# Reordering the last attention group's tail and the start of the MoE preparation across the Pool, Scalar, Vector and Tensor engine programs

A Trainium2 kernel in raw Bass, reviewed for correctness before it was run.

## The reference

~~~python
import numpy as np
import jax
import jax.numpy as jnp
def _softmax(x, axis=-1):
    return jax.nn.softmax(x, axis=axis)
def _gelu(x):
    return jax.nn.gelu(x, approximate=True)
def _silu(x):
    return jax.nn.silu(x)
def _sigmoid(x):
    return jax.nn.sigmoid(x)
def _layernorm(x, axis=-1, eps=1e-05):
    m = jnp.mean(x, axis=axis, keepdims=True)
    v = jnp.var(x, axis=axis, keepdims=True)
    return (x - m) / jnp.sqrt(v + eps)
def _scatter_add(tgt, idx, src, axis=0):
    return tgt.at[idx].add(src)
def _segment_sum(src, seg, n):
    return jax.ops.segment_sum(src, seg, n)
kernel_name = 'mk_sandwich_d1_jaxref_r8_128839'
def setup_inputs(seed: int=0):
    np.random.seed(seed)
    _w = jnp.asarray
    def _L0_attn_setup():
        import jax, jax.numpy as jnp
        import numpy as np
        INFTY_APPROX = 1e+30
        ROTARY_BASE = 10000.0
        ATTN_SCALE = 1.0 / 128.0
        def rope(x):
            T, D = (x.shape[-2], x.shape[-1])
            half = D // 2
            pos = jnp.arange(T, dtype=jnp.float32)[:, None]
            freqs = jnp.power(ROTARY_BASE, -jnp.arange(half, dtype=jnp.float32) / half)[None, :]
            rad = pos * freqs
            cos = jnp.cos(rad).astype(x.dtype)
            sin = jnp.sin(rad).astype(x.dtype)
            even, odd = jnp.split(x, 2, axis=-1)
            r_even = even * cos - odd * sin
            r_odd = even * sin + odd * cos
            return jnp.concatenate([r_even, r_odd], axis=-1)
        key = jax.random.key(seed)
        ks = jax.random.split(key, 5)
        B, T, M, H, D = (2, 256, 256, 16, 128)
        stddev = M ** (-0.5)
        return {'x': jax.random.normal(ks[0], (B, T, M), dtype=jnp.float32), 'wq': stddev * jax.random.normal(ks[1], (M, H, D), dtype=jnp.float32), 'wk': stddev * jax.random.normal(ks[2], (M, H, D), dtype=jnp.float32), 'wv': stddev * jax.random.normal(ks[3], (M, H, D), dtype=jnp.float32), 'wo': stddev * jax.random.normal(ks[4], (H, D, M), dtype=jnp.float32)}
    _L0_attn_in = _L0_attn_setup()
    def _L0_ffn_setup():
        import jax, jax.numpy as jnp
        import numpy as np
        ALPHA = 1.702
        LIMIT = 7.0
        TOP_K = 4
        B, S, H = (1, 128, 256)
        E, D = (16, 256)
        key = jax.random.key(seed)
        ks = jax.random.split(key, 7)
        s = 0.02
        return {'hidden_states': jax.random.normal(ks[0], (B, S, H), dtype=jnp.float32), 'router_weight': jax.random.normal(ks[1], (E, H), dtype=jnp.float32) * s, 'router_bias': jax.random.normal(ks[2], (E,), dtype=jnp.float32) * s, 'gate_up_proj': jax.random.normal(ks[3], (E, H, 2 * D), dtype=jnp.float32) * s, 'gate_up_proj_bias': jax.random.normal(ks[4], (E, 2 * D), dtype=jnp.float32) * s, 'down_proj': jax.random.normal(ks[5], (E, D, H), dtype=jnp.float32) * s, 'down_proj_bias': jax.random.normal(ks[6], (E, H), dtype=jnp.float32) * s}
    _L0_ffn_in = _L0_ffn_setup()
    _d = {'L0_attn_x': _L0_attn_in['x'], 'L0_attn_wq': _L0_attn_in['wq'], 'L0_attn_wk': _L0_attn_in['wk'], 'L0_attn_wv': _L0_attn_in['wv'], 'L0_attn_wo': _L0_attn_in['wo'], 'L0_ffn_router_weight': _L0_ffn_in['router_weight'], 'L0_ffn_router_bias': _L0_ffn_in['router_bias'], 'L0_ffn_gate_up_proj': _L0_ffn_in['gate_up_proj'], 'L0_ffn_gate_up_proj_bias': _L0_ffn_in['gate_up_proj_bias'], 'L0_ffn_down_proj': _L0_ffn_in['down_proj'], 'L0_ffn_down_proj_bias': _L0_ffn_in['down_proj_bias']}
    _x0 = _d['L0_attn_x']
    _d['L0_attn_x'] = jax.random.normal(jax.random.fold_in(jax.random.key(seed), 1), (4, 256, 256), dtype=_x0.dtype)
    del _x0
    return _d
def reference(L0_attn_x, L0_attn_wq, L0_attn_wk, L0_attn_wv, L0_attn_wo, L0_ffn_router_weight, L0_ffn_router_bias, L0_ffn_gate_up_proj, L0_ffn_gate_up_proj_bias, L0_ffn_down_proj, L0_ffn_down_proj_bias):
    def _L0_attn_ref(x, wq, wk, wv, wo):
        import jax, jax.numpy as jnp
        import numpy as np
        INFTY_APPROX = 1e+30
        ROTARY_BASE = 10000.0
        ATTN_SCALE = 1.0 / 128.0
        def rope(x):
            T, D = (x.shape[-2], x.shape[-1])
            half = D // 2
            pos = jnp.arange(T, dtype=jnp.float32)[:, None]
            freqs = jnp.power(ROTARY_BASE, -jnp.arange(half, dtype=jnp.float32) / half)[None, :]
            rad = pos * freqs
            cos = jnp.cos(rad).astype(x.dtype)
            sin = jnp.sin(rad).astype(x.dtype)
            even, odd = jnp.split(x, 2, axis=-1)
            r_even = even * cos - odd * sin
            r_odd = even * sin + odd * cos
            return jnp.concatenate([r_even, r_odd], axis=-1)
        T = x.shape[1]
        q = jnp.einsum('bim,mhd->bhid', x, wq)
        k = jnp.einsum('bim,mhd->bhid', x, wk)
        v = jnp.einsum('bim,mhd->bhid', x, wv)
        q = rope(q)
        k = rope(k)
        mult = jnp.asarray(ATTN_SCALE ** 0.5, dtype=x.dtype)
        s = jnp.einsum('bhid,bhjd->bhij', q * mult, k * mult)
        i = jnp.arange(T)[:, None]
        j = jnp.arange(T)[None, :]
        mask = jnp.less(i, j).astype(s.dtype)[None, None, :, :]
        s = s - jnp.asarray(INFTY_APPROX, dtype=s.dtype) * mask
        p = jax.nn.softmax(s, axis=-1)
        o = jnp.einsum('bhij,bhjd->bhid', p, v)
        r = jnp.einsum('bhid,hdm->bim', o, wo)
        return r
    def _L0_ffn_ref(hidden_states, router_weight, router_bias, gate_up_proj, gate_up_proj_bias, down_proj, down_proj_bias):
        import jax, jax.numpy as jnp
        import numpy as np
        ALPHA = 1.702
        LIMIT = 7.0
        TOP_K = 4
        B, S, H = (1, 128, 256)
        E, D = (16, 256)
        batch, seq, hdim = hidden_states.shape
        x = hidden_states.reshape(-1, hdim)
        T = x.shape[0]
        logits = x @ router_weight.T + router_bias
        top_val, top_idx = jax.lax.top_k(logits, TOP_K)
        top_val = jax.nn.softmax(top_val, axis=-1)
        router_scores = jnp.zeros_like(logits).at[jnp.arange(T)[:, None], top_idx].set(top_val)
        gate_up = jnp.einsum('th,ehd->etd', x, gate_up_proj) + gate_up_proj_bias[:, None, :]
        gate = gate_up[..., ::2]
        up = gate_up[..., 1::2]
        gate = jnp.minimum(gate, LIMIT)
        up = jnp.clip(up, -LIMIT, LIMIT)
        glu = gate * jax.nn.sigmoid(gate * ALPHA)
        out = jnp.einsum('etd,edh->eth', (up + 1.0) * glu, down_proj) + down_proj_bias[:, None, :]
        out = out * router_scores.T[:, :, None]
        out = out.sum(axis=0)
        return out.reshape(batch, seq, hdim)
    x = L0_attn_x
    x = x + _layernorm(_L0_attn_ref(_layernorm(x, axis=-1), L0_attn_wq, L0_attn_wk, L0_attn_wv, L0_attn_wo), axis=-1)
    x = x + _layernorm(_L0_ffn_ref(_layernorm(x, axis=-1), L0_ffn_router_weight, L0_ffn_router_bias, L0_ffn_gate_up_proj, L0_ffn_gate_up_proj_bias, L0_ffn_down_proj, L0_ffn_down_proj_bias), axis=-1)
    return x
_drawn_inputs = setup_inputs
def setup_inputs(seed=0):
    import zlib
    import numpy as np
    out = dict(_drawn_inputs(seed))
    spreads = {}
    factors = {}
    for name, (base, spread) in spreads.items():
        noise = np.random.default_rng([zlib.crc32(name.encode()), seed]).standard_normal(out[name].shape)
        drawn = base * np.exp(spread * noise) if base else spread * noise
        out[name] = jnp.asarray(drawn.astype(out[name].dtype))
    for name, factor in factors.items():
        out[name] = (out[name] * factor).astype(out[name].dtype)
    return out
~~~

## The kernel before

This version passed the check below.

Parts that the change does not touch are left out, as marked.

~~~python
from contextlib import ExitStack
import numpy as np
import concourse.bass as bass
from concourse import mybir
F32 = mybir.dt.float32
F32R = mybir.dt.float32r
ALU = mybir.AluOpType
ACT = mybir.ActivationFunctionType
AX_X = mybir.AxisListType.X
P = 128
B, T, M = 4, 256, 256
H, D = 16, 128
E, DF, TOP = 16, 256, 4
N = B * T
KM = M // P
TILES = N // P
HALF = N // 2
GROUPS = H // 2
PAIRS = 2 * B
QK_CHUNKS = 8
LEAD = 4
EPS = 1e-5
NEG = -1e30
ALPHA, LIMIT = 1.702, 7.0
SENTINEL = -3.0e38
FILL = 3.0e38
# ... lines 27 to 30 left out
def block_kernel(nc, x_d, wq_d, wk_d, wv_d, wo_d, rw_d, rb_d, gu_d, gub_d, dn_d, dnb_d,
                 rope_cos_d, rope_sin_d, mask_d, ident_d, out_d):
    ctx = ExitStack()
    with ctx:
        def sb(name, shape, dt=F32):
            return ctx.enter_context(nc.sbuf_tensor(name, shape, dt))
        def sem(name):
            return ctx.enter_context(nc.semaphore(name))
# ... lines 39 to 65 left out
        V = sb("V", [P, B, 2, 2 * D])
# ... lines 67 to 108 left out
        bank = [ctx.enter_context(nc.psum_tensor(f"bank{i}", [P, 512], F32)) for i in range(8)]
# ... lines 110 to 114 left out
        XT_BANKS = [bank[i] for i in (2, 3, 4, 6, 0, 1, 4, 5)]
# ... lines 116 to 188 left out
        def step_rc(e, q):
            return (q % 2, q // 2) if halves_first(e) else (q // 2, q % 2)
        NORMS = ([("x", u) for u in range(4)] + [("a", 0), ("a", 1), ("b", 0), ("b", 1), ("a", 2), ("a", 3), ("b", 2), ("b", 3)]
                 + [("moe", u) for u in range(4)])
        APPLIED = [n for n in NORMS if n[0] != "a"]
        V_CHUNK = {2: (0, 2), 3: (0, 3), 6: (1, 0), 7: (1, 1)}
# ... lines 195 to 203 left out
        def _(sp):
# ... lines 205 to 229 left out
            sp.dma_start(dnb[:, :], dnb_d).then_inc(dma_small, 16)
            with sp.Fori(1, GROUPS) as g:
                sp.wait_ge(pool_qk[0], g)
                load_qk(0, g)
# ... lines 234 to 254 left out
        def _(pool):
# ... lines 256 to 258 left out
            pool.wait_ge(pool_const, 1)
            def power(kind, u):
                n = NORMS.index((kind, u))
                cols = slice(2 * n, 2 * n + 2)
                pool.wait_ge(dve_var, n + 1)
                pool.tensor_tensor(rstd[:, cols], var_eps[:, cols], minus_half[:, :], ALU.pow).then_inc(pool_rstd, 1)
                pool.wait_ge(pool_rstd, n + 1)
                pool.tensor_tensor(shift[:, cols], minus_mean[:, cols], rstd[:, cols], ALU.mult).then_inc(pool_shift, 1)
            def low(out, raw, high, ready, n, done):
                pool.wait_ge(ready, n)
                pool.tensor_tensor(out, raw, high.bitcast(F32), ALU.subtract).then_inc(done, 1)
            def low_qk(a, g):
                low(qk_l[a][:, :, :, :], raw_qk[a][:, :, :, :], qk_h[a][:, :, :, :], act_qk[a], g + 1, pool_qk[a])
            def low_v(g):
                low(wv_l[:, :, :], raw_v[:, :, :], wv_h[:, :, :], act_wv, g + 1, pool_v)
            def low_o(a, g):
                low(wo_l[a][:, :], raw_o[a][:, :], wo_h[a][:, :], act_wo[a], g + 1, pool_o[a])
            def times_sine(n, w):
                pool.wait_ge(act_swap, n + 1)
                v = by_sin[:, w, :].rearrange("p (b t) -> p b t", b=2)
                pool.tensor_tensor(v, v, rope_sin[:, :].unsqueeze(1).broadcast_to([P, 2, T]), ALU.mult).then_inc(pool_sin, 1)
            def slot(g, p, last):
                if not (last and p >= QK_CHUNKS - LEAD):
                    times_sine(QK_CHUNKS * g + p + LEAD, p % 2)
                if p == 1:
                    low_o(1, g)
                if not last:
                    if p == 2:
                        low_qk(0, g + 1)
                    if p == 4:
                        low_qk(1, g + 1)
                    if p == 5:
                        low_v(g + 1)
                    if p == 7:
                        low_o(0, g + 1)
            power("x", 0)
            power("x", 1)
            low_qk(0, 0)
            power("x", 2)
            low_qk(1, 0)
            power("x", 3)
            pool.wait_ge(dma_rope, 32)
            for n in range(LEAD):
                times_sine(n, n % 2)
                if n == 1:
                    low_v(0)
            low_o(0, 0)
            with pool.Fori(0, GROUPS - 1) as g:
                for p in range(PAIRS):
                    slot(g, p, False)
            for p in range(PAIRS):
                slot(GROUPS - 1, p, True)
            def gu_view(r):
                return raw_gu[:, :, :].rearrange("p k (d s) -> p k s d", s=2)[:, :, :, r * P:(r + 1) * P]
            def low_gu(r, e):
                low(gu_l[r][:, :, :, :], gu_view(r), gu_h[r][:, :, :, :], act_gu[r], e + 1, pool_gu[r])
            def low_dn(e):
                low(dn_l[:, :, :], raw_dn[:, :, :], dn_h[:, :, :], act_dn, e + 1, pool_dn)
            low_gu(0, 0)
            low_gu(1, 0)
            for kind, u in NORMS[4:12]:
                power(kind, u)
                if (kind, u) == ("a", 1):
                    low_dn(0)
            def low_act(e, q):
                r, c = step_rc(e, q)
                pool.wait_ge(act_act, 4 * e + q + 1)
                pool.tensor_tensor(actT_l[:, r, c * HALF:(c + 1) * HALF], act[:, q % 2, :],
                                   actT_h[:, r, c * HALF:(c + 1) * HALF].bitcast(F32),
                                   ALU.subtract).then_inc(pool_act, 1)
            def expert(e):
                low_gu(1, e)
                low_gu(0, e + 1)
                low_act(e, 0)
                low_act(e, 1)
                low_dn(e)
                low_act(e, 2)
                low_act(e, 3)
            for q in range(4):
                if q == 2:
                    low_gu(0, 1)
                low_act(0, q)
            with pool.Fori(1, E - 1) as e:
                expert(e)
            low_gu(1, E - 1)
            low_act(E - 1, 0)
            low_act(E - 1, 1)
            low_dn(E - 1)
            low_act(E - 1, 2)
            for u in range(4):
                power("moe", u)
        @block.scalar
        def _(sc):
            def copy(out, in_):
                return sc.activation(out, in_, ACT.Copy)
            def high_qk(a, g, free=True):
                sc.wait_ge(dma_qk[a], 32 * g + 32)
                if free:
                    sc.wait_ge(pe_qk, QK_CHUNKS * g - 2 + 2 * a)
                copy(qk_h[a][:, :, :, :], raw_qk[a][:, :, :, :]).then_inc(act_qk[a], 1)
            def high_v(g, free=True):
                sc.wait_ge(dma_v, 16 * g + 16)
                if free:
                    sc.wait_ge(pe_v, 4 * g)
                copy(wv_h[:, :, :], raw_v[:, :, :]).then_inc(act_wv, 1)
            def high_o(a, g, free=True):
                sc.wait_ge(dma_o[a], 16 * g + 16)
                if free:
                    sc.wait_ge(pe_r, PAIRS * g - (0 if a else 2))
                copy(wo_h[a][:, :], raw_o[a][:, :]).then_inc(act_wo[a], 1)
            def swap(n, w):
                sc.wait_ge(dve_cos, n + 1)
                sc.wait_ge(dve_rope, n - 1) if not (isinstance(n, int) and n < 2) else None
                copy(by_sin[0:64, w, :], ps_qk[w][64:128, :])
                copy(by_sin[64:128, w, :], ps_qk[w][0:64, :]).then_inc(act_swap, 1)
            def softmax_exp(g, p):
                k = PAIRS * g + p
                sc.wait_ge(dve_max, k + 1)
                if not (isinstance(k, int) and k < 2):
# ... lines 378 to 394 left out
            def probT_out(g, p):
                sc.wait_ge(pe_pT, PAIRS * g + p + 1)
                copy(probT[:, :], ps_pT[:, 0:P + T]).then_inc(act_pT, 1)
            def slot(g, p, first, last):
                if not (first and p == 0):
                    oT_high(g - (p == 0), (p - 1) % PAIRS)
                if not (last and p == PAIRS - 1):
                    softmax_exp(g + (p == PAIRS - 1), (p + 1) % PAIRS)
                probT_out(g, p)
                if not (last and p >= QK_CHUNKS - LEAD):
                    swap(QK_CHUNKS * g + p + LEAD, p % 2)
                if p in V_CHUNK and not (last and V_CHUNK[p][0]):
                    dg, b = V_CHUNK[p]
                    free = None if first and not dg else PAIRS * (g + dg - 1) + 4 * (b // 2) + 2 + b % 2 + 1
                    values(4 * (g + dg) + b, b, free)
                if p == 1:
                    high_o(1, g, not first)
                if not last:
                    if p == 2:
                        high_qk(0, g + 1)
# ... lines 415 to 418 left out
                    if p == 7:
                        high_o(0, g + 1)
            def normalise(kind, u, out, src):
                n = NORMS.index((kind, u))
                sc.wait_ge(pool_shift, n + 1)
                for i in range(2):
# ... lines 425 to 428 left out
                n = NORMS.index(("a", u))
                sc.wait_ge(pool_shift, n + 1)
                for i in range(2):
                    m = sc.activation(x[:, 2 * u + i, :], x[:, 2 * u + i, :], ACT.Identity, bias=shift[:, 2 * n + i:2 * n + i + 1])
                m.then_inc(act_x, 1)
            def xT_high(n, bank_of):
                sc.wait_ge(pe_xT, n + 1)
                c = (n % 4) * T
                copy(xT_h[:, :, c:c + T], bank_of[:, :].rearrange("p (k t) -> p k t", k=KM)).then_inc(act_xT, 1)
            normalise("x", 0, xn, x)
            high_qk(0, 0, False)
            normalise("x", 1, xn, x)
            xT_high(0, XT_BANKS[0])
            xT_high(1, XT_BANKS[1])
            high_qk(1, 0, False)
            normalise("x", 2, xn, x)
            swap(0, 0)
            normalise("x", 3, xn, x)
            swap(1, 1)
            high_v(0, False)
            xT_high(2, XT_BANKS[2])
            swap(2, 0)
            xT_high(3, XT_BANKS[3])
            swap(3, 1)
            high_o(0, 0, False)
            values(0, 0, None)
            softmax_exp(0, 0)
            values(1, 1, None)
            for p in range(PAIRS):
                slot(0, p, True, False)
            with sc.Fori(1, GROUPS - 1) as g:
                for p in range(PAIRS):
                    slot(g, p, False, False)
            def gu_view(r):
                return raw_gu[:, :, :].rearrange("p k (d s) -> p k s d", s=2)[:, :, :, r * P:(r + 1) * P]
            def high_gu(r, e, free=True):
                sc.wait_ge(dma_gu, 16 * e + 16)
                if free:
                    sc.wait_ge(pe_gu, 3 if isinstance(e, int) and e == 1 and r == 0 else 4 * e - 2 + 2 * r)
                for k in range(KM):
                    c = copy(gu_h[r][:, k, :, :], gu_view(r)[:, k, :, :])
                c.then_inc(act_gu[r], 1)
            def high_dn(e, free=True):
                sc.wait_ge(dma_dn, 16 * e + 16)
                if free:
                    sc.wait_ge(pe_dn, 4 * e)
                copy(dn_h[:, :, :], raw_dn[:, :, :]).then_inc(act_dn, 1)
            for p in range(4):
                slot(GROUPS - 1, p, False, True)
            for p in range(4, PAIRS):
                oT_high(GROUPS - 1, p - 1)
                if p == 4:
                    softmax_exp(GROUPS - 1, p + 1)
                probT_out(GROUPS - 1, p)
                if p + 2 < PAIRS:
                    softmax_exp(GROUPS - 1, p + 2)
                if p in (5, 6):
                    high_gu(p - 5, 0, False)
                if p == 7:
                    high_dn(0, False)
            oT_high(GROUPS - 1, PAIRS - 1)
            def gelu(e, q, first):
                s = 4 * e + q
                sc.wait_ge(dve_gate, s + 1)
                if not (first and q < 2):
                    sc.wait_ge(dve_act, s - 1)
                sc.activation(glu[:, q % 2, :], gate[:, q % 2, :], ACT.Gelu_apprx_sigmoid).then_inc(act_glu, 1)
            def act_high(e, q, first):
                s = 4 * e + q
                r, c = step_rc(e, q)
                sc.wait_ge(dve_act, s + 1)
                if not first:
                    sc.wait_ge(pe_dn, 4 * (e - 1) + 2 * c + 2)
                copy(actT_h[:, r, c * HALF:(c + 1) * HALF], act[:, q % 2, :]).then_inc(act_act, 1)
            def expert(e):
                high_gu(1, e)
                gelu(e, 0, False)
                gelu(e, 1, False)
                high_gu(0, e + 1)
                act_high(e, 0, False)
                gelu(e, 2, False)
                act_high(e, 1, False)
                high_dn(e)
                act_high(e, 2, False)
                gelu(e, 3, False)
                act_high(e, 3, False)
            normalise("b", 0, xn, x)
            xT_high(4, XT_BANKS[4])
            normalise("b", 1, xn, x)
            xT_high(5, XT_BANKS[5])
            normalise("b", 2, xn, x)
            normalise("b", 3, xn, x)
            xT_high(6, XT_BANKS[6])
            xT_high(7, XT_BANKS[7])
            gelu(0, 0, True)
            act_high(0, 0, True)
            gelu(0, 1, True)
            act_high(0, 1, True)
            for c in range(2):
                sc.wait_ge(pe_logitsT, c + 1)
                sc.activation(logitsT[:, c * HALF:(c + 1) * HALF], bank[6 + c][0:E, :], ACT.Identity,
                              bias=rb[:, 0:1]).then_inc(act_logits, 1)
            high_gu(0, 1)
            gelu(0, 2, True)
            sc.wait_ge(dve_small, 8)
            sc.activation(expo[:, :, :], shifted[:, :, :], ACT.Exp).then_inc(act_small, 1)
            act_high(0, 2, True)
            gelu(0, 3, True)
            act_high(0, 3, True)
            with sc.Fori(1, E - 1) as e:
                expert(e)
            high_gu(1, E - 1)
            for q in range(4):
                gelu(E - 1, q, False)
# ... lines 543 to 549 left out
        def _(dve):
            steps = [0]
            def chain(ins):
                steps[0] += 1
                ins.then_inc(dve_stat, 1)
                dve.wait_ge(dve_stat, steps[0])
            def row_stats(src, kind, u):
                n = NORMS.index((kind, u))
                tiles = slice(2 * u, 2 * u + 2)
                for t in (2 * u, 2 * u + 1):
# ... lines 560 to 566 left out
                dve.tensor_scalar(var_eps[:, cols], mean_var[:, tiles, 1], EPS, None, ALU.add).then_inc(dve_var, 1)
            def xT_low(n):
                dve.wait_ge(act_xT, n + 1)
                c = (n % 4) * T
                dve.tensor_tensor(xT_l[:, :, c:c + T], XT_BANKS[n][:, :].rearrange("p (k t) -> p k t", k=KM),
                                  xT_h[:, :, c:c + T].bitcast(F32), ALU.subtract).then_inc(dve_xT, 1)
            for u in range(4):
                dve.wait_ge(dma_x[u], 16)
                row_stats(x, "x", u)
                if u == 2:
                    xT_low(0)
                    xT_low(1)
            def cosine(n, w):
                dve.wait_ge(pe_qk, n + 1)
# ... lines 581 to 585 left out
            def rotate(n, w, j, free):
# ... lines 587 to 590 left out
                dve.tensor_tensor(qkT[:, w, j, :], by_cos[:, w, :], by_sin[:, w, :], ALU.add).then_inc(dve_rope, 1)
            def await_scores(g, p):
                k = PAIRS * g + p
                dve.wait_ge(pe_s, k + 1)
                if not (isinstance(k, int) and k < 2):
                    dve.wait_ge(act_exp, k - 1)
                dve.memset(row_sum[:, p % 2, :], 0.0)
            def row_max(p):
                for i, (lo, hi) in enumerate([(0, P), (P, P + T)]):
                    m = dve.tensor_tensor_reduce(score[:, p % 2, lo:hi], ps_s[:, lo:hi], mask[:, P:T] if i == 0 else mask[:, :],
                                                 -1.0 / D, FILL, ALU.add, ALU.min, row_bias[:, p % 2, i:i + 1])
                m.then_inc(dve_max, 1)
            def normalise_prob(g, p):
                k = PAIRS * g + p
                dve.wait_ge(act_exp, k + 1)
# ... lines 606 to 615 left out
            def add_attn(g, p):
# ... lines 617 to 619 left out
                dve.tensor_tensor(v, ps_r[b % 2][:, :].rearrange("p (s m) -> p s m", s=2), v, ALU.add).then_inc(dve_attn, 1)
            def slot(g, p, first, last):
                if not (last and p == PAIRS - 1):
                    await_scores(g + (p == PAIRS - 1), (p + 1) % PAIRS)
                    row_max((p + 1) % PAIRS)
                if not (first and p == 0):
                    oT_low(g - (p == 0), (p - 1) % PAIRS)
                if not (last and p > QK_CHUNKS - LEAD):
                    n, unit = QK_CHUNKS * g + p + LEAD - 1, (p + LEAD - 1) // 2
                    free = None if first and unit < 4 else PAIRS * g + 2 * unit - 6
                    rotate(n, (p + 1) % 2, unit % 4, free)
                if not (last and p >= QK_CHUNKS - LEAD):
                    cosine(QK_CHUNKS * g + p + LEAD, p % 2)
                if not (last and p == PAIRS - 1):
                    normalise_prob(g + (p == PAIRS - 1), (p + 1) % PAIRS)
                if not (first and p < 2) and pair_head((p - 2) % PAIRS):
                    add_attn(g - (p < 2), (p - 2) % PAIRS)
            dve.wait_ge(dma_rope, 32)
            for n in range(LEAD):
                cosine(n, n % 2)
                if n >= 1:
                    rotate(n - 1, (n - 1) % 2, (n - 1) // 2, None)
            xT_low(2)
            xT_low(3)
            await_scores(0, 0)
            dve.wait_ge(dma_mask, 16)
            row_max(0)
            normalise_prob(0, 0)
            dve.wait_ge(pool_const, 3)
            for p in range(PAIRS):
                slot(0, p, True, False)
            with dve.Fori(1, GROUPS - 1) as g:
                for p in range(PAIRS):
                    slot(g, p, False, False)
            def attn_stats(u):
                dve.wait_ge(dve_attn, 4 * (GROUPS - 1) + u + 1)
                row_stats(attn, "a", u)
            def residual(u):
                n = NORMS.index(("a", u))
                dve.wait_ge(pool_rstd, n + 1)
                for i in range(2):
                    m = dve.scalar_tensor_tensor(out=x[:, 2 * u + i, :], in0=attn[:, 2 * u + i, :],
                                                 scalar=rstd[:, 2 * n + i:2 * n + i + 1], in1=x[:, 2 * u + i, :],
                                                 op0=ALU.mult, op1=ALU.add)
                chain(m)
                row_stats(x, "b", u)
            def small_tables():
                dve.wait_ge(pe_small, 1)
                dve.tensor_copy(gate_bias[:, :], ps_v[:, 0:2 * E])
                dve.tensor_scalar(up_bias[:, :], ps_v[:, 2 * E:4 * E], 1.0, None, ALU.add)
                dve.tensor_copy(rwT_h[:, :, :], ps_v[:, 4 * E:6 * E].rearrange("p (k e) -> p k e", k=KM)).then_inc(dve_small, 1)
                dve.wait_ge(dve_small, 1)
                dve.tensor_tensor(rwT_l[:, :, :], ps_v[:, 4 * E:6 * E].rearrange("p (k e) -> p k e", k=KM),
                                  rwT_h[:, :, :].bitcast(F32), ALU.subtract).then_inc(dve_small, 1)
            for p in range(4):
                slot(GROUPS - 1, p, False, True)
            for p in range(4, PAIRS):
                if p == 4:
                    await_scores(GROUPS - 1, p + 1)
                    row_max(p + 1)
                oT_low(GROUPS - 1, p - 1)
                if p == 4:
                    rotate(QK_CHUNKS * GROUPS - 1, 1, 3, PAIRS * GROUPS - 8)
                if p < 6:
                    add_attn(GROUPS - 1, p - 2)
                if p + 1 < PAIRS:
                    normalise_prob(GROUPS - 1, p + 1)
                if p + 2 < PAIRS:
                    await_scores(GROUPS - 1, p + 2)
                    row_max(p + 2)
                if p in (5, 6):
                    attn_stats(p - 5)
            residual(0)
            oT_low(GROUPS - 1, PAIRS - 1)
            residual(1)
            small_tables()
            add_attn(GROUPS - 1, PAIRS - 2)
            attn_stats(2)
            add_attn(GROUPS - 1, PAIRS - 1)
            attn_stats(3)
            xT_low(4)
            xT_low(5)
            residual(2)
            residual(3)
            def router():
                dve.wait_ge(pe_logits, 1)
                dve.tensor_copy(logits[:, :, 0:E], bank[6][:, 0:TILES * E].rearrange("p (t e) -> p t e", e=E)).then_inc(dve_small, 1)
                dve.wait_ge(dve_small, 3)
                for t in range(TILES):
                    m = dve.max(best[:, t, :], logits[:, t, 0:E])
                m.then_inc(dve_small, 1)
                dve.wait_ge(dve_small, 4)
                dve.memset(best[:, :, TOP:8], SENTINEL).then_inc(dve_small, 1)
                dve.wait_ge(dve_small, 5)
                for t in range(TILES):
                    m = dve.match_replace(marked[:, t, :], best[:, t, :], logits[:, t, :], FILL)
                m.then_inc(dve_small, 1)
                dve.wait_ge(dve_small, 6)
                dve.tensor_tensor(chosen[:, :, :], marked[:, :, 0:E], logits[:, :, 0:E], ALU.not_equal).then_inc(dve_small, 1)
                dve.tensor_tensor(shifted[:, :, :], logits[:, :, 0:E], best[:, :, 0:1].broadcast_to([P, TILES, E]),
                                  ALU.subtract).then_inc(dve_small, 1)
                dve.wait_ge(act_small, 1)
                dve.wait_ge(dve_small, 8)
                dve.tensor_tensor(weight[:, :, :], expo[:, :, :], chosen[:, :, :], ALU.mult).then_inc(dve_small, 1)
                dve.wait_ge(dve_small, 9)
                dve.tensor_reduce(wsum[:, :], weight[:, :, :], AX_X, ALU.add).then_inc(dve_small, 1)
                dve.wait_ge(dve_small, 10)
                dve.reciprocal(wrec[:, :], wsum[:, :]).then_inc(dve_small, 1)
                dve.wait_ge(dve_small, 11)
                dve.tensor_tensor(route[:, :, :], weight[:, :, :], wrec[:, :].unsqueeze(2).broadcast_to([P, TILES, E]),
                                  ALU.mult).then_inc(dve_route, 1)
            def turned_route():
                for c in range(2):
                    dve.wait_ge(pe_routeT, c + 1)
                    dve.tensor_copy(routeT[:, c * HALF:(c + 1) * HALF], bank[4 + c][0:E, :]).then_inc(dve_routeT, 1)
            def start_moe():
                for u in range(4):
                    dve.wait_ge(pe_dnb, u + 1)
                    dve.tensor_copy(moe[:, 2 * u:2 * u + 2, :], bank[4 + u][:, :].rearrange("p (s m) -> p s m", s=2)).then_inc(dve_moe, 1)
                dve.wait_ge(dve_moe, 4)
            def add_moe(e, c, batches=(0, 1)):
                for w in batches:
                    dve.wait_ge(pe_dn, 4 * e + 2 * c + w + 1)
                    if not (isinstance(e, int) and e == 0):
                        dve.wait_ge(dve_moe, 4 * e + 2 * c + w + 1)
                    for s in range(2):
                        t = 4 * c + 2 * w + s
                        m = dve.scalar_tensor_tensor(out=moe[:, t, :], in0=ps_dn[c][w][:, s * M:(s + 1) * M],
                                                     scalar=route[:, t, bass.ds(e, 1)], in1=moe[:, t, :],
                                                     op0=ALU.mult, op1=ALU.add)
                    m.then_inc(dve_moe, 1)
            def clamp(e, q, first):
                s = 4 * e + q
                r, _ = step_rc(e, q)
                dve.wait_ge(pe_gu, s + 1)
                if not (first and q < 2):
                    dve.wait_ge(act_glu, s - 1)
# ... lines 757 to 776 left out
            clamp(0, 0, True)
            xT_low(6)
            xT_low(7)
            gated(0, 0, True)
            clamp(0, 1, True)
# ... lines 782 to 822 left out
        def _(pe):
            def product(out, pairs, first=True, last=True):
                terms = [t for lh, ll, rh, rl in pairs for t in ((lh, rh), (lh, rl), (ll, rh))]
                for i, (lhs, rhs) in enumerate(terms):
                    m = pe.matmul(out, lhs, rhs, start=first and i == 0, stop=last and i == len(terms) - 1,
                                  skip_group_check=not (first and last))
                return m
            def turn_rows(kind, u, n):
                pe.wait_ge(act_norm, APPLIED.index((kind, u)) + 1)
                for s in range(2):
                    for k in range(KM):
# ... lines 834 to 837 left out
                pe.wait_ge(pool_qk[a], group + 1)
                if free:
                    pe.wait_ge(act_swap, n - 1)
                cols = slice(c * HALF, (c + 1) * HALF)
                product(ps_qk[w][:, :], [(qk_h[a][:, w, k, :], qk_l[a][:, w, k, :], xT_h[:, k, cols], xT_l[:, k, cols])
                                         for k in range(KM)]).then_inc(pe_qk, 1)
            def v_chunk(m, b, group, free):
                pe.wait_ge(pool_v, group + 1)
                if free:
                    pe.wait_ge(act_v, m)
                for s in range(2):
                    cols = slice((2 * b + s) * P, (2 * b + s + 1) * P)
                    v = product(ps_v[:, s * T:(s + 1) * T], [(xT_h[:, k, cols], xT_l[:, k, cols], wv_h[:, k, :], wv_l[:, k, :])
                                                             for k in range(KM)])
                v.then_inc(pe_v, 1)
            def scores(g, p, free):
                j, o = p // 2, (p % 2) * T
                if p % 2 == 0:
                    pe.wait_ge(dve_rope, QK_CHUNKS * g + 2 * j + 2)
                if free:
                    pe.wait_ge(dve_max, PAIRS * g + p)
                pe.matmul(ps_s[:, 0:P], qkT[:, 0, j, o:o + P], qkT[:, 1, j, o:o + P], start=True, stop=True)
                pe.matmul(ps_s[:, P:P + T], qkT[:, 0, j, o + P:o + T], qkT[:, 1, j, o:o + T],
                          start=True, stop=True).then_inc(pe_s, 1)
            def turn_prob(g, p, free):
                pe.wait_ge(dve_norm, PAIRS * g + p + 1)
                if free:
                    pe.wait_ge(act_pT, PAIRS * g + p)
                for i in range(3):
                    m = pe.transpose(ps_pT[:, i * P:(i + 1) * P], prob[:, p % 2, i * P:(i + 1) * P], ident[:, :])
                m.then_inc(pe_pT, 1)
            def weigh_values(g, p, free):
                a, b = pair_head(p), pair_batch(p)
                pe.wait_ge(act_pT, PAIRS * g + p + 1)
                pe.wait_ge(act_v, 4 * g + b + 1)
                if free:
                    pe.wait_ge(dve_oT, PAIRS * g + p)
                pe.matmul(ps_oT[:, 0:T], V[:, b, 0, a * D:(a + 1) * D], probT[:, 0:T], start=True, stop=False,
                          skip_group_check=True)
                pe.matmul(ps_oT[:, P:T], V[:, b, 1, a * D:(a + 1) * D], probT[:, T:T + P], start=False, stop=True,
                          skip_group_check=True).then_inc(pe_oT, 1)
            def output_rows(g, p, first):
                a, b = pair_head(p), pair_batch(p)
                pe.wait_ge(dve_oT, PAIRS * g + p + 1)
                pe.wait_ge(pool_o[a], g + 1)
                if a == 0 and not (first and p < 2):
                    pe.wait_ge(dve_attn, 4 * g + 2 * (p // 4) + p % 2 - 1)
                for s in range(2):
                    m = product(ps_r[b % 2][:, s * M:(s + 1) * M],
                                [(oT_h[:, p % 2, s * P:(s + 1) * P], oT_l[:, p % 2, s * P:(s + 1) * P], wo_h[a][:, :], wo_l[a][:, :])],
                                first=(a == 0 and s == 0), last=(a == 1))
                m.then_inc(pe_r, 1)
            def slot(g, p, first, last):
                if not (last and p >= QK_CHUNKS - LEAD):
                    unit = (p + LEAD) // 2
                    qk_chunk(QK_CHUNKS * g + p + LEAD, p % 2, unit % 2, (unit // 2) % 2, g + (unit >= 4), True)
                turn_prob(g, p, not (first and p == 0))
                if not (first and p == 0):
                    output_rows(g - (p == 0), (p - 1) % PAIRS, first and p != 0)
                if not (last and p >= PAIRS - 2):
                    scores(g + (p >= PAIRS - 2), (p + 2) % PAIRS, True)
                if p in V_CHUNK and not (last and V_CHUNK[p][0]):
                    dg, b = V_CHUNK[p]
                    v_chunk(4 * (g + dg) + b, b, g + dg, True)
                weigh_values(g, p, not (first and p == 0))
            pe.wait_ge(dma_ident, 16)
            turn_rows("x", 0, 0)
            turn_rows("x", 1, 1)
            pe.wait_ge(dve_xT, 2)
            qk_chunk(0, 0, 0, 0, 0, False)
            qk_chunk(1, 1, 0, 0, 0, False)
            turn_rows("x", 2, 2)
            qk_chunk(2, 0, 1, 0, 0, True)
            turn_rows("x", 3, 3)
            qk_chunk(3, 1, 1, 0, 0, True)
            v_chunk(0, 0, 0, False)
            scores(0, 0, False)
            v_chunk(1, 1, 0, True)
            pe.wait_ge(dve_xT, 4)
            scores(0, 1, True)
            for p in range(PAIRS):
                slot(0, p, True, False)
            with pe.Fori(1, GROUPS - 1) as g:
                for p in range(PAIRS):
                    slot(g, p, False, False)
            for p in range(PAIRS):
                slot(GROUPS - 1, p, False, True)
                if p == 4:
                    pe.wait_ge(act_v, 4 * GROUPS)
                    pe.wait_ge(dma_small, 64)
                    for s in range(2):
                        rows = gub_rows[:, :].rearrange("q (d s) -> q s d", s=2)[:, s, :]
                        pe.transpose(ps_v[:, s * 2 * E:(s + 1) * 2 * E], rows, ident[0:2 * E, 0:2 * E])
                    for k in range(KM):
                        m = pe.transpose(ps_v[:, (4 + k) * E:(5 + k) * E], rw[:, k * P:(k + 1) * P], ident[0:E, 0:E])
                    m.then_inc(pe_small, 1)
            output_rows(GROUPS - 1, PAIRS - 1, False)
            def gate_up(e, q, free):
                r, c = step_rc(e, q)
                pe.wait_ge(pool_gu[r], e + 1)
                if free:
                    pe.wait_ge(dve_up, 4 * e + q - 1)
                cols = slice(c * HALF, (c + 1) * HALF)
                for w in range(2):
                    m = product(ps_gu[q % 2][w][:, :],
                                [(gu_h[r][:, k, w, :], gu_l[r][:, k, w, :], xT_h[:, k, cols], xT_l[:, k, cols])
                                 for k in range(KM)])
                m.then_inc(pe_gu, 1)
            def down(e, c):
                if c == 0:
                    pe.wait_ge(pool_dn, e + 1)
                if c and halves_first(e) and e:
                    pe.wait_ge(pool_act, 4 * e + 3)
                    pe.wait_ge(dve_low, 1)
                elif halves_first(e):
                    pe.wait_ge(pool_act, 4 * e + 2 * c + 2)
                else:
                    pe.wait_ge(pool_act, 4 * e + c + 3)
                for w in range(2):
# ... lines 957 to 1012 left out
_INS = ["L0_attn_x", "L0_attn_wq", "L0_attn_wk", "L0_attn_wv", "L0_attn_wo", "L0_ffn_router_weight", "L0_ffn_router_bias",
# ... lines 1014 to 1027 left out
def kernel(**inputs):
# ... lines 1029 to 1033 left out
    for name, a in {**given, **_tables()}.items():
        arrays[f"in_{name}_dram"] = a
        args.append(nc.dram_tensor(f"in_{name}_dram", a.shape, mybir.dt.from_np(a.dtype), kind="ExternalInput").ap())
    args.append(nc.dram_tensor("out_0_dram", (B, T, M), F32, kind="ExternalOutput").ap())
# ... lines 1038 to 1041 left out
~~~

## The change

The change shortens the hand-over from the last attention group to the MoE phase. The Tensor engine issues the remaining score matmuls ahead of the probability transposes. The Vector engine takes the matching row maxima at the head of each tail step and normalises probabilities before it adds attention output. The splitting of expert 0's gate/up weights is spread over other slots on Scalar and Pool, and `xT_low(4)` moves ahead of the last `add_attn`, so that each engine has work while it waits.

~~~diff
--- before.py
+++ after.py
@@ -314,11 +314,12 @@
                 low(gu_l[r][:, :, :, :], gu_view(r), gu_h[r][:, :, :, :], act_gu[r], e + 1, pool_gu[r])
             def low_dn(e):
                 low(dn_l[:, :, :], raw_dn[:, :, :], dn_h[:, :, :], act_dn, e + 1, pool_dn)
             low_gu(0, 0)
-            low_gu(1, 0)
             for kind, u in NORMS[4:12]:
                 power(kind, u)
+                if (kind, u) == ("a", 0):
+                    low_gu(1, 0)
                 if (kind, u) == ("a", 1):
                     low_dn(0)
             def low_act(e, q):
                 r, c = step_rc(e, q)
@@ -481,10 +482,10 @@
                     softmax_exp(GROUPS - 1, p + 1)
                 probT_out(GROUPS - 1, p)
                 if p + 2 < PAIRS:
                     softmax_exp(GROUPS - 1, p + 2)
-                if p in (5, 6):
-                    high_gu(p - 5, 0, False)
+                if p in (4, 6):
+                    high_gu((p - 4) // 2, 0, False)
                 if p == 7:
                     high_dn(0, False)
             oT_high(GROUPS - 1, PAIRS - 1)
             def gelu(e, q, first):
@@ -673,32 +674,30 @@
                                   rwT_h[:, :, :].bitcast(F32), ALU.subtract).then_inc(dve_small, 1)
             for p in range(4):
                 slot(GROUPS - 1, p, False, True)
             for p in range(4, PAIRS):
-                if p == 4:
-                    await_scores(GROUPS - 1, p + 1)
-                    row_max(p + 1)
+                for ahead in (1, 2) if p == 4 else (2,):
+                    if p + ahead < PAIRS:
+                        await_scores(GROUPS - 1, p + ahead)
+                        row_max(p + ahead)
                 oT_low(GROUPS - 1, p - 1)
                 if p == 4:
                     rotate(QK_CHUNKS * GROUPS - 1, 1, 3, PAIRS * GROUPS - 8)
+                if p + 1 < PAIRS:
+                    normalise_prob(GROUPS - 1, p + 1)
                 if p < 6:
                     add_attn(GROUPS - 1, p - 2)
-                if p + 1 < PAIRS:
-                    normalise_prob(GROUPS - 1, p + 1)
-                if p + 2 < PAIRS:
-                    await_scores(GROUPS - 1, p + 2)
-                    row_max(p + 2)
                 if p in (5, 6):
                     attn_stats(p - 5)
             residual(0)
             oT_low(GROUPS - 1, PAIRS - 1)
             residual(1)
             small_tables()
             add_attn(GROUPS - 1, PAIRS - 2)
             attn_stats(2)
+            xT_low(4)
             add_attn(GROUPS - 1, PAIRS - 1)
             attn_stats(3)
-            xT_low(4)
             xT_low(5)
             residual(2)
             residual(3)
             def router():
@@ -890,12 +889,15 @@
             def slot(g, p, first, last):
                 if not (last and p >= QK_CHUNKS - LEAD):
                     unit = (p + LEAD) // 2
                     qk_chunk(QK_CHUNKS * g + p + LEAD, p % 2, unit % 2, (unit // 2) % 2, g + (unit >= 4), True)
+                early = last and p >= QK_CHUNKS - LEAD
+                if early and p < PAIRS - 2:
+                    scores(g, p + 2, True)
                 turn_prob(g, p, not (first and p == 0))
                 if not (first and p == 0):
                     output_rows(g - (p == 0), (p - 1) % PAIRS, first and p != 0)
-                if not (last and p >= PAIRS - 2):
+                if not early:
                     scores(g + (p >= PAIRS - 2), (p + 2) % PAIRS, True)
                 if p in V_CHUNK and not (last and V_CHUNK[p][0]):
                     dg, b = V_CHUNK[p]
                     v_chunk(4 * (g + dg) + b, b, g + dg, True)
~~~

## The check

The check is the build for the chip, then a run in the instruction-level simulator with its race detector on. The run must end, and the outputs must be finite and agree with the reference within bounds. The ways it can end:

A. it passes
B. a data race: two accesses to the same memory (SBUF, PSUM or DRAM) that nothing orders, a PSUM bank conflict among them
C. a semaphore race: a wait that different increments can meet, or an increment or clear that is not ordered with a wait and can change what the wait sees
D. deadlock or hang: instructions wait on each other for ever, whether the build finds the cycle, the simulator stops, or the run times out
E. NaN or inf turns up in an output or on the way
F. wrong values: finite, but they differ from the reference by more than the check allows
G. a read of memory that was never written or still holds another tile's data, or an access out of bounds
H. the build refuses the kernel: no space, an operand or instruction that the hardware rules do not allow, or a check of the builder such as low-precision accumulation
I. the chip stops the program with an error

## The review, before the run

The highest risk is cross-engine ordering in the unrolled tail, where `g = GROUPS - 1 = 7`. Every engine runs in program order and semaphores are explicit, so each moved wait needs its producer traced.

**Vector tail at p = 4 (least trusted).** The new loop `for ahead in (1, 2) if p == 4 else (2,)` runs `await_scores(7, 5)`, `row_max(5)`, `await_scores(7, 6)` and `row_max(6)`. Only after that come `oT_low(7, 3)` and `rotate(QK_CHUNKS * GROUPS - 1, 1, 3, ...)`.
- `await_scores(7, 6)` has k = 62 and executes `dve.wait_ge(pe_s, 63)`. The 63rd increment of `pe_s` belongs to `scores(7, 6)`.
- `scores(7, 6)` has j = 3 and is even, so PE first executes `pe.wait_ge(dve_rope, QK_CHUNKS * g + 2 * j + 2)`, which is 56 + 6 + 2 = 64.
- Each `rotate` adds one to `dve_rope`. The shared slots rotate n = 8g + p + 3, so slots 0 to 3 of group 7 cover n = 59 to 62. After slot 3 the count is 63.
- The 64th increment comes only from `rotate(63, 1, 3, 56)`, which now stands behind `await_scores(7, 6)` in the same Vector stream.

Vector waits for `pe_s` 63 while it holds 62. PE waits for `dve_rope` 64 while it holds 63. Neither wait can be met. The dependency is real, because pair 6 reads `qkT[:, 1, 3, :]`, which that rotate writes. The old order put `rotate` before `await_scores(7, 6)`, so it had no such cycle.

**Could anything else free it?** No other call rotates chunk 63. Its inputs are available: `cosine(63)` and `swap(63)` are issued in slot 3, and `times_sine(63, ...)` in Pool's slot 3. Only program order holds the rotate back. The PE move does not create the cycle, since `scores(7, 6)` needs the rotate wherever PE issues it.

**Spread of the stall.** PE sits in `scores(7, 6)` ahead of `turn_prob(7, 4)`, so `pe_pT` stays at 60. Scalar's `probT_out(7, 4)` waits for 61. Scalar therefore never reaches `high_gu(0, 0)`, and Pool stays in `low_gu(0, 0)` waiting on `act_gu[0]`.

**Reaching that point.** `scores(7, 4)` needs `dve_rope` 62, given by `rotate(61)` in slot 2. `scores(7, 5)` needs `dve_max` 61, given by `row_max` for pair 4 in slot 3. `await_scores(7, 5)` therefore passes, and the stop is at pair 6.

**Other moved pieces.**
- Scalar's `high_gu((p - 4) // 2, 0, False)` gives r = 0 at p = 4 and r = 1 at p = 6. Each runs once, so the counts are unchanged.
- Pool's `low_gu(1, 0)` follows `power("a", 0)`. Norm indices stay in order, so the `pool_rstd` and `pool_shift` counts still match, and this order alone creates no cycle.
- PE issues each remaining score once: `early` covers p = 4 and 5, and `not early` covers p < 4. The `ps_s` reuse is still guarded by `dve_max`.
- `add_attn` after `normalise_prob` still precedes `attn_stats(0)` and `attn_stats(1)`. Both `add_attn(7, 2)` and `add_attn(7, 3)` are issued once.
- `xT_low(4)` before `add_attn(7, 7)` needs `act_xT` 5, through `residual(0)`, `power("b", 0)` and `normalise("b", 0)`. In the visible code none of these needs `add_attn(7, 7)`. The PE side of that chain is left out.
- Shapes, dtypes, matmul start flags and arithmetic are unchanged.

No changed access gets to run unordered before the stop, so a race report ahead of the hang is unlikely.

Chances: A 2%, B 1%, C 1%, D 94%, E 0.5%, F 0.5%, G 0.5%, H 0.5%, I 0%.
Forecast: D.

## The result

The version deadlocked.

~~~text
DeadlockException: Deadlock detected!
simulate(): machine quiescent with 18 timeline(s) still parked — deadlock:
  core 0 I-122: parked on SemWait { wait: SyncWait { sync_type: semaphore, id: 125, ant_name: Some("pool_gu0"), wait_mode: sem_ge_reg, wait_value: None, wait_reg: Some("SP_SP___fori_116_i_snap_119") }, receive_overhead_ns: 0 }
  core 0 I-1548: parked on SemWait { wait: SyncWait { sync_type: semaphore, id: 170, ant_name: Some("pe_s"), wait_mode: sem_ge_imm, wait_value: Some(63), wait_reg: None }, receive_overhead_ns: 11 }
  core 0 I-250: parked on SemWait { wait: SyncWait { sync_type: semaphore, id: 143, ant_name: Some("act_gu0"), wait_mode: sem_ge_imm, wait_value: Some(1), wait_reg: None }, receive_overhead_ns: 35 }
  core 0 I-252: parked on DeviceAcquire { device: Engine { engine: Pool, component: WAIT_STAGE }, role: OTHER, parts: DeviceParts { mask: 65535, mode: 0 } }
  core 0 I-254: parked on DeviceAcquire { device: Engine { engine: Pool, component: WAIT_STAGE }, role: OTHER, parts: DeviceParts { mask: 65535, mode: 0 } }
  core 0 I-256: parked on DeviceAcquire { device: Engine { engine: Pool, component: WAIT_STAGE }, role: OTHER, parts: DeviceParts { mask: 65535, mode: 0 } }
  core 0 I-258: parked on DeviceAcquire { device: Engine { engine: Pool, component: WAIT_STAGE }, role: OTHER, parts: DeviceParts { mask: 65535, mode: 0 } }
  core 0 I-260: parked on DeviceAcquire { device: Engine { engine: Pool, component: WAIT_STAGE }, role: OTHER, parts: DeviceParts { mask: 65535, mode: 0 } }
  core 0 I-262: parked on DeviceAcquire { device: Engine { engine: Pool, component: WAIT_STAGE }, role: OTHER, parts: DeviceParts { mask: 65535, mode: 0 } }
  core 0 I-264: parked on DeviceAcquire { device: Engine { engine: Pool, component: WAIT_STAGE }, role: OTHER, parts: DeviceParts { mask: 65535, mode: 0 } }
  core 0 I-266: parked on DeviceAcquire { device: Engine { engine: Pool, component: WAIT_STAGE }, role: OTHER, parts: DeviceParts { mask: 65535, mode: 0 } }
  core 0 I-274: parked on DeviceAcquire { device: Engine { engine: Pool, component: ISSUE_QUEUE }, role: OTHER, parts: DeviceParts { mask: 65535, mode: 0 } }
  core 0 I-2956: parked on SemWait { wait: SyncWait { sync_type: semaphore, id: 153, ant_name: Some("dve_rope"), wait_mode: sem_ge_imm, wait_value: Some(64), wait_reg: None }, receive_overhead_ns: 12 }
  core 0 I-810: parked on SemWait { wait: SyncWait { sync_type: semaphore, id: 171, ant_name: Some("pe_pT"), wait_mode: sem_ge_imm, wait_value: Some(61), wait_reg: None }, rece
~~~

## The repair

A later version passed the same check. Against the failing version:

~~~diff
--- before.py
+++ after.py
@@ -669,27 +669,30 @@
                 dve.tensor_copy(gate_bias[:, :], ps_v[:, 0:2 * E])
                 dve.tensor_scalar(up_bias[:, :], ps_v[:, 2 * E:4 * E], 1.0, None, ALU.add)
                 dve.tensor_copy(rwT_h[:, :, :], ps_v[:, 4 * E:6 * E].rearrange("p (k e) -> p k e", k=KM)).then_inc(dve_small, 1)
                 dve.wait_ge(dve_small, 1)
                 dve.tensor_tensor(rwT_l[:, :, :], ps_v[:, 4 * E:6 * E].rearrange("p (k e) -> p k e", k=KM),
                                   rwT_h[:, :, :].bitcast(F32), ALU.subtract).then_inc(dve_small, 1)
             for p in range(4):
                 slot(GROUPS - 1, p, False, True)
             for p in range(4, PAIRS):
-                for ahead in (1, 2) if p == 4 else (2,):
-                    if p + ahead < PAIRS:
-                        await_scores(GROUPS - 1, p + ahead)
-                        row_max(p + ahead)
+                ahead = p + (1 if p == 4 else 2)
+                if ahead < PAIRS:
+                    await_scores(GROUPS - 1, ahead)
+                    row_max(ahead)
                 oT_low(GROUPS - 1, p - 1)
                 if p == 4:
                     rotate(QK_CHUNKS * GROUPS - 1, 1, 3, PAIRS * GROUPS - 8)
                 if p + 1 < PAIRS:
                     normalise_prob(GROUPS - 1, p + 1)
+                if p == 4:
+                    await_scores(GROUPS - 1, p + 2)
+                    row_max(p + 2)
                 if p < 6:
                     add_attn(GROUPS - 1, p - 2)
                 if p in (5, 6):
                     attn_stats(p - 5)
             residual(0)
             oT_low(GROUPS - 1, PAIRS - 1)
             residual(1)
             small_tables()
             add_attn(GROUPS - 1, PAIRS - 2)
@@ -884,19 +887,19 @@
                 for s in range(2):
                     m = product(ps_r[b % 2][:, s * M:(s + 1) * M],
                                 [(oT_h[:, p % 2, s * P:(s + 1) * P], oT_l[:, p % 2, s * P:(s + 1) * P], wo_h[a][:, :], wo_l[a][:, :])],
                                 first=(a == 0 and s == 0), last=(a == 1))
                 m.then_inc(pe_r, 1)
             def slot(g, p, first, last):
                 if not (last and p >= QK_CHUNKS - LEAD):
                     unit = (p + LEAD) // 2
                     qk_chunk(QK_CHUNKS * g + p + LEAD, p % 2, unit % 2, (unit // 2) % 2, g + (unit >= 4), True)
-                early = last and p >= QK_CHUNKS - LEAD
+                early = last and p > QK_CHUNKS - LEAD
                 if early and p < PAIRS - 2:
                     scores(g, p + 2, True)
                 turn_prob(g, p, not (first and p == 0))
                 if not (first and p == 0):
                     output_rows(g - (p == 0), (p - 1) % PAIRS, first and p != 0)
                 if not early:
                     scores(g + (p >= PAIRS - 2), (p + 2) % PAIRS, True)
                 if p in V_CHUNK and not (last and V_CHUNK[p][0]):
                     dg, b = V_CHUNK[p]
~~~

## Which parts matter

Each of these was run through the same check:

- only the part of the repair at lines 678 to 681 (from `for ahead in (1, 2) if p == 4 else (2,):`) of the failing version: deadlocked, as before
- only the part of the repair at lines 687 to 687 (from `if p < 6:`) of the failing version: deadlocked, as before
- only the part of the repair at lines 893 to 893 (from `early = last and p >= QK_CHUNKS - LEAD`) of the failing version: deadlocked, as before
- the repair without its part at lines 678 to 681 (from `for ahead in (1, 2) if p == 4 else (2,):`) of the failing version: deadlocked, as before
- the repair without its part at lines 687 to 687 (from `if p < 6:`) of the failing version: deadlocked, as before
- the repair without its part at lines 893 to 893 (from `early = last and p >= QK_CHUNKS - LEAD`) of the failing version: passed the check

## Why

**Counts before the tail step.** All numbers are for `g = GROUPS - 1 = 7`.

- The Vector prologue rotates chunks 0 to 2. Each later slot p rotates `QK_CHUNKS * g + p + LEAD - 1`. Slots 0 to 3 of group 7 therefore rotate chunks 59 to 62, and `dve_rope` stands at 63.
- The Tensor engine issues pairs (0,0) and (0,1) in its prologue, then pair p + 2 in each slot p. After slot 3 of group 7 it has issued pair (7,5), and `pe_s` stands at 62.

**Order in the two engine programs.** The Vector step p = 4 begins with `for ahead in (1, 2) if p == 4 else (2,):`. In code order it runs:

1. `await_scores(7, 5)` and `row_max(5)`;
2. `await_scores(7, 6)` and `row_max(6)`;
3. `oT_low(7, 3)`;
4. `rotate(QK_CHUNKS * GROUPS - 1, 1, 3, PAIRS * GROUPS - 8)`.

The rotate of chunk 63 is the only source of the 64th `dve_rope`, and it stands behind the wait for pair 6.

The Tensor engine's `scores(7, 6)` has j = 3 and p even. It first executes `pe.wait_ge(dve_rope, QK_CHUNKS * g + 2 * j + 2)`, a wait for 64. Only after that come the matmuls that give the 63rd `pe_s`.

**The cycle.** `await_scores(7, 6)` has k = 62 and waits for `pe_s` 63. That needs `scores(7, 6)`, which waits for `dve_rope` 64. That needs the rotate queued behind the Vector wait. The tool prints both ends: `pe_s` with `wait_value: Some(63)` and `dve_rope` with `wait_value: Some(64)`.

**The other parked waits follow from it.** In slot 4 the Tensor engine has `scores(7, 6)` ahead of `turn_prob(7, 4)`. Scalar's `probT_out(7, 4)` therefore waits for `pe_pT` 61. Scalar's `high_gu(0, 0)` comes later, so Pool's `low_gu(0, 0)` waits for `act_gu0` 1, with more Pool instructions queued behind it. The SP wait on `pool_gu0` depends on Pool in turn.

**What the repair does.** Its first Vector part uses `ahead = p + (1 if p == 4 else 2)`, so step 4 awaits only pair 5 at its head. Its second adds `await_scores(GROUPS - 1, p + 2)` and `row_max(p + 2)` under `if p == 4:`, after the rotate and `normalise_prob`. Together they put the rotate before the wait on its consumer, which cures the cycle.

The runs show that both parts are needed:

- With the second part missing, with or without the third, the version still deadlocks. By reading, pair 6 then gets no row maximum. The next step awaits pair 7, while `scores(7, 7)` waits for `dve_max` 63 against a count of 62. The messages of these runs are not shown.
- With the first part missing, the old loop still awaits pair 6 too early, and every such run deadlocked.

The third part, `early = last and p > QK_CHUNKS - LEAD`, is not needed. The repair without it passed, and that part alone still deadlocked. Issuing the score matmuls early on the Tensor engine was not the fault.

The moved `high_gu`, `low_gu(1, 0)`, `xT_low(4)` and `add_attn` calls stay in the passing version and have nothing to do with it.

**Not settled.** The semaphore values held at the stop are counted from the code, not printed. The tool text lists 14 of the 18 timelines, the last one cut off.

## On a chip

The same hang is to be expected on a chip, though no chip run is shown: both waits are explicit in the code and the increment that each one needs lies behind the other wait. The Trainium skill, "Debugging Trainium Hangs", names an unsatisfiable set of semaphore waits as a cause of hangs, and such an execute fails with `NRT_TIMEOUT` or status 1204.

## The review in hindsight

The forecast and the cause were both right. The deciding step was to put numbers on the moved wait: `pe_s` 63 for pair 6, `dve_rope` 64 for the matmuls that give it, and 63 rotates issued so far. The search for the 64th then led to `rotate(63, 1, 3, 56)` behind the wait in the same stream.

The question "Could anything else free it?" closed the alternatives, and the spread of the stall predicted the `pe_pT` 61 and `act_gu0` waits that the tool printed.

The statement that the Tensor engine move does not create the cycle was confirmed. The repair passed without its change to `early`, and that change alone still deadlocked.

The review left the `xT_low(4)` move partly open, because the Tensor side of that chain is left out. The passing repair keeps the move, which settles it. No real flaw is visible.

## What to carry to other kernels

When a wait is hoisted within one engine's program, list the increments that engine issues between the new and the old place. Then follow the hoisted wait back through the other engines and check that its producer needs none of them, directly or through a further wait. Do this with real counts in an unrolled tail, where the last producer may stand alone, as the single `rotate` did here. When an early call is removed, check that its work is issued again later: removing the early wait without putting it back still deadlocked.
